# A change to a kernel

A Trainium2 kernel in Tile for eight cores. Each change is traced through the code before it is run; then its result is given, and at the end why.

## The inputs

From the reference program:

~~~python
kernel_name = 'mk_macaron_d1_jaxref_r8_f296b4'
~~~

The reference program's inputs, by name, type and shape, before any split over the cores:

~~~text
L0_attn_x: bfloat16 [4, 512, 128]
L0_attn_wq: bfloat16 [128, 16, 64]
L0_attn_bq: bfloat16 [16, 64]
L0_attn_wk: bfloat16 [128, 16, 64]
L0_attn_bk: bfloat16 [16, 64]
L0_attn_wv: bfloat16 [128, 16, 64]
L0_attn_bv: bfloat16 [16, 64]
L0_attn_wo: bfloat16 [16, 64, 128]
L0_attn_bo: bfloat16 [128]
L0_ffn_gate_w: bfloat16 [128, 8]
L0_ffn_gate_b: bfloat16 [8]
L0_ffn_w1: bfloat16 [8, 128, 512]
L0_ffn_b1: bfloat16 [8, 512]
L0_ffn_w2: bfloat16 [8, 512, 128]
L0_ffn_b2: bfloat16 [8, 128]
L0_ffn_ln_g: bfloat16 [128]
L0_ffn_ln_b: bfloat16 [128]
~~~

## The kernel

This version passes the check below.

~~~python
import concourse.bass as bass
from concourse import mybir
from concourse.libnrt import get_dma_mask_from_physical, logical_to_physical_core_id
AF = mybir.ActivationFunctionType
OP = mybir.AluOpType
BF = mybir.dt.bfloat16
F32 = mybir.dt.float32
ET = mybir.EngineType
EPS_LN = 1e-5
EPS_Z = 1e-6
TEMP = 0.9
NE = 8
def input_shard_spec():
    return {"L0_attn_x": ("core_a", ("core_b", "hbm"), None), "L0_attn_wo": (("core_b", "hbm"), None, None)}
def _route(arm, rank):
    lg = arm.logical
    node = arm.node_id_4
    me = logical_to_physical_core_id(lg, node, trn_type="TRN2")
    dst = logical_to_physical_core_id(lg - lg % 8 + rank, node, trn_type="TRN2")
    mask = get_dma_mask_from_physical(me, dst)
    return dict(pid=dst % 8, routing_id=arm.pa.rid, dma_engine_mask=mask), bin(mask).count("1")
def kernel(tc, ins, outs):
    nc = tc.nc
    V, S, G, T = nc.vector, nc.scalar, nc.gpsimd, nc.tensor
    out = outs[0]
    ins = {k: v[tuple(slice(None) for _ in v.shape)] for k, v in ins.items()}
    nosync = mybir.DependencyInfo(mybir.DependencyClass.NoSync, mybir.DependencyReason.DATA)
    def behind(i, after):
        tc.add_manual_dep(i.ins, after.ins.name, nosync, reason="issue order")
    with (
        tc.sbuf_pool(name="const", bufs=1) as cp,
        tc.sbuf_pool(name="work", bufs=4) as wp,
        tc.sbuf_pool(name="small", bufs=6) as sp,
        tc.psum_pool(name="big", bufs=4) as pbig,
        tc.psum_pool(name="py", bufs=2) as py,
        tc.psum_pool(name="pf", bufs=1) as pf,
        tc.psum_pool(name="pm", bufs=1) as pm,
    ):
        def row_bc(ap, n, p=128):
            return ap.rearrange("(o d) -> o d", o=1).to_broadcast([p, n])
        def ctile(shape, dt, name):
            return cp.tile(shape, dt, name=name)
        x0 = ctile([128, 2, 128], BF, "x0")
        w1s = ctile([128, NE, 512], BF, "w1s")
        w1 = ctile([128, NE, 512], BF, "w1")
        w2 = ctile([128, NE, 4, 128], BF, "w2")
        gwb = ctile([128, 8], BF, "gwb")
        g0b = ctile([128, 8], BF, "g0b")
        b2sb = ctile([8, 128], BF, "b2sb")
        lng_b = ctile([128, 128], BF, "lng_b")
        lnb_b = ctile([128, 128], BF, "lnb_b")
        bo_b = ctile([128, 128], BF, "bo_b")
        bq_r = ctile([64, 128], BF, "bq_r")
        mone = ctile([128, 1], F32, "mone")
        bkv = ctile([128, 512], BF, "bkv")
        wk = ctile([128, 1024], BF, "wk")
        wv = ctile([128, 1024], BF, "wv")
        wq = ctile([128, 1024], BF, "wq")
        wo = ctile([128, 2, 128], BF, "wo")
        wtile = ctile([128, 512], BF, "wtile")
        idf = ctile([128, 128], F32, "idf")
        idb = ctile([128, 128], BF, "idb")
        mt = ctile([128, 128], BF, "mt")
        mhalf = ctile([128, 1], F32, "mhalf")
        xn = ctile([128, 4, 128], F32, "xn")
        ones = ctile([128, 128], BF, "ones")
        dum = ctile([128, 1], F32, "dum")
        gw = ctile([128, 8], F32, "gw")
        gp = ctile([128, 128], F32, "gp")
        lnb_h = ctile([128, 128], F32, "lnb_h")
        ind = ctile([64, 4, 128], BF, "ind")
        selz = ctile([16, 8, 2, 64], BF, "selz")
        ksb = ctile([128, 2, 8, 16], BF, "ksb")
        kvp = ctile([128, 2, 4, 136], BF, "kvp")
        kvr = ctile([128, 2, 4, 136], BF, "kvr")
        kv2 = ctile([128, 2, 2, 128], F32, "kv2")
        kvs = ctile([128, 2, 128], BF, "kvs")
        w2s = ctile([128, 2, 2, 128], BF, "w2s")
        gath = ctile([128, 2, 8, 128], BF, "gath")
        x1 = ctile([128, 2, 128], F32, "x1")
        x2 = ctile([128, 2, 128], F32, "x2")
        x1b = ctile([128, 2, 128], F32, "x1b")
        xo = ctile([128, 2, 128], BF, "xo")
        xaT = ctile([128, 2, 128], BF, "xaT")
        km = ctile([128, 2, 1024], BF, "km")
        vv = ctile([128, 2, 1024], BF, "vv")
        qm = ctile([128, 2, 8, 128], BF, "qm")
        qz = ctile([128, 2, 8, 128], BF, "qz")
        W2 = ctile([128, 2, 8, 128], BF, "W2")
        late = [G.memset(bkv[:], 1.0), G.memset(bq_r[:], 1.0)]
        P = nc.sync
        def ld_w1(e):
            P.dma_start(out=w1s[:, e:e + 2], in_=ins["L0_ffn_w1"][e:e + 2].rearrange("e d f -> d e f"))
        def ld_w2(e):
            P.dma_start(out=w2[:, e:e + 2], in_=ins["L0_ffn_w2"][e:e + 2].rearrange("e (p j) d -> p e j d", j=4))
        P.dma_start(out=x0[:], in_=ins["L0_attn_x"].rearrange("b p d -> p b d"))
        ld_w1(0)
        P.dma_start(out=w1[127:128], in_=ins["L0_ffn_b1"].rearrange("(o e) f -> o e f", o=1))
        ld_w1(2)
        ld_w2(0)
        ld_w1(4)
        ld_w2(2)
        ld_w1(6)
        ld_w2(4)
        P.dma_start(out=b2sb[:], in_=ins["L0_ffn_b2"])
        ld_w2(6)
        P.dma_start(out=lng_b[:], in_=row_bc(ins["L0_ffn_ln_g"], 128))
        P.dma_start(out=lnb_b[:], in_=row_bc(ins["L0_ffn_ln_b"], 128))
        P.dma_start(out=wk[:], in_=ins["L0_attn_wk"].rearrange("f h d -> f (h d)"))
        P.dma_start(out=bkv[0:33:32], in_=ins["L0_attn_bk"].rearrange("(a h) d -> a (h d)", a=2))
        P.dma_start(out=bkv[64:97:32], in_=ins["L0_attn_bv"].rearrange("(a h) d -> a (h d)", a=2))
        P.dma_start(out=wv[:], in_=ins["L0_attn_wv"].rearrange("f h d -> f (h d)"))
        P.dma_start(out=bo_b[:], in_=row_bc(ins["L0_attn_bo"], 128))
        P.dma_start(out=wq[:], in_=ins["L0_attn_wq"].rearrange("f h d -> f (h d)"))
        bq_f = ins["L0_attn_bq"].rearrange("(c t) d -> c (t d)", t=2)
        P.dma_start(out=bq_r[0:4, :], in_=bq_f[0:4])
        P.dma_start(out=bq_r[32:36, :], in_=bq_f[4:8])
        P.dma_start(out=wo[:], in_=ins["L0_attn_wo"].rearrange("(c t) m f -> (t m) c f", t=2))
        class Blk:
            pass
        last_pow = [None]
        def rstd(mv):
            ve = sp.tile([128, 1], F32, name="ve")
            V.tensor_scalar(ve[:], mv[:, 1:2], EPS_LN, None, op0=OP.add)
            r = sp.tile([128, 1], F32, name="rstd")
            last_pow[0] = G.tensor_tensor(r[:], ve[:], mhalf[:], op=OP.pow)
            return r
        def stats(xap):
            st = sp.tile([128, 6], F32, name="st")
            V.bn_stats(st[:], xap)
            mv = sp.tile([128, 2], F32, name="mv")
            V.bn_aggr(mv[:], st[:])
            return mv, rstd(mv)
        def prep(e, act):
            ps = pbig.tile([128, 512], F32, name="big")
            T.matmul(ps[:], mt[:], w1s[:, e, :], start=True, stop=True)
            if act:
                S.copy(w1[0:127, e], ps[0:127])
            else:
                V.tensor_copy(w1[0:127, e], ps[0:127])
        def normed(k, i, xb, mv, r):
            V.tensor_scalar(xn[:, i, 0:127], xb[:, 0:127], mv[:, 0:1], r[:], op0=OP.subtract, op1=OP.mult)
            k.tp = pm.tile([128, 128], F32, name="m")
            T.transpose(k.tp[:], xn[:, i], idf[:])
            k.xT = wp.tile([128, 128], BF, name="xT")
            V.tensor_copy(k.xT[:], k.tp[:])
            k.xTf = wp.tile([128, 128], F32, name="xTf")
            S.copy(k.xTf[:], k.tp[:])
        def gates(k):
            lg = pm.tile([128, 8], F32, name="m")
            T.matmul(lg[:], k.xTf[:], gw[:], start=True, stop=True)
            yield
            u = sp.tile([128, 8], F32, name="u")
            V.tensor_copy(u[:], lg[:])
            yield
            mx = sp.tile([128, 8], F32, name="mx")
            V.max(mx[:], u[:])
            yield
            a = sp.tile([128, 8], F32, name="a")
            V.scalar_tensor_tensor(a[:], u[:], mx[:, 0:1], u[:], op0=OP.subtract, op1=OP.add)
            yield
            w = sp.tile([128, 8], F32, name="w")
            V.tensor_scalar(w[:], a[:], mx[:, 1:2], None, op0=OP.subtract)
            th = sp.tile([128, 8], F32, name="th")
            S.activation(th[:], w[:], AF.Tanh, scale=0.5 / TEMP)
            yield
            kh = sp.tile([128, 8], F32, name="kh")
            V.tensor_scalar(kh[:], u[:], mx[:, 1:2], 0.5, op0=OP.is_ge, op1=OP.mult)
            yield
            k.p = sp.tile([128, 8], F32, name="p")
            V.scalar_tensor_tensor(k.p[:], th[:], 1.0, kh[:], op0=OP.add, op1=OP.mult)
            k.acc = wp.tile([128, 128], F32, name="acc")
            yield
        def up(k, e):
            k.h = getattr(k, "h", {})
            hps = pbig.tile([128, 4, 128], F32, name="big")
            for j in range(4):
                T.matmul(hps[:, j], w1[:, e, :].rearrange("d (p j) -> d j p", j=4)[:, j, :], k.xT[:], start=True, stop=True, skip_group_check=True)
            k.h[e] = wp.tile([128, 4, 128], BF, name="hT")
            return S.activation(k.h[e][:], hps[:], AF.Gelu)
        def down(k, e, first):
            y = py.tile([128, 128], F32, name="y")
            for j in range(4):
                T.matmul(y[:], k.h[e][:, j], w2[:, e, j], start=(j == 0), stop=(j == 3))
            if first:
                V.tensor_scalar(k.acc[:], y[:], k.p[:, e:e + 1], None, op0=OP.mult)
            else:
                V.scalar_tensor_tensor(k.acc[:], y[:], k.p[:, e:e + 1], k.acc[:], op0=OP.mult, op1=OP.add)
        def pT(k):
            ptp = pm.tile([8, 128], F32, name="m")
            T.transpose(ptp[:], k.p[:], idf[:])
            k.pT = sp.tile([8, 128], BF, name="pT")
            V.tensor_copy(k.pT[:], ptp[:])
        def bias2(k):
            yb = py.tile([128, 128], F32, name="y")
            T.matmul(yb[:], k.pT[:], b2sb[:], start=True, stop=True)
            V.tensor_tensor(k.acc[:], yb[:], k.acc[:], op=OP.add)
        def finish(k, xres, dst):
            xb2 = wp.tile([128, 128], F32, name="xb2")
            G.tensor_tensor(xb2[:], xres, lnb_h[:], op=OP.add)
            mv, r = stats(k.acc[:])
            t = wp.tile([128, 128], F32, name="t")
            V.scalar_tensor_tensor(t[:], k.acc[:], mv[:, 0:1], gp[:], op0=OP.subtract, op1=OP.mult)
            yield
            V.scalar_tensor_tensor(dst, t[:], r[:], xb2[:], op0=OP.mult, op1=OP.add)
        def ln2(b):
            mv, r = stats(x1[:, b])
            G.tensor_tensor(x1b[:, b], x1[:, b], bo_b[:], op=OP.add)
            yield
            xnb = wp.tile([128, 128], BF, name="xnb")
            V.tensor_scalar(xnb[:], x1[:, b], mv[:, 0:1], r[:], op0=OP.subtract, op1=OP.mult)
            yield
            tp = pm.tile([128, 128], BF, name="m")
            T.transpose(tp[:], xnb[:], idb[:])
            V.tensor_copy(xaT[:, b], tp[:])
            yield
        def chain1(k, b):
            yield from finish(k, x0[:, b], x1[:, b])
            yield from ln2(b)
        def exps(ps):
            e = wp.tile([128, 512], BF, name="e")
            S.activation(e[:], ps, AF.Exp, bias=mone[:])
            return e
        def phi(dst, ps, e):
            V.scalar_tensor_tensor(dst, e[:], 1.0, ps, op0=OP.min, op1=OP.max)
        def kvmm(b, gs):
            pss = []
            for g in gs:
                ps = pbig.tile([128, 512], F32, name="big")
                pss.append(ps)
                n = 2 if g < 2 else 1
                T.matmul(ps[:], ones[32 * g:32 * g + n, :], bkv[32 * g:32 * g + n, :], start=True, stop=False, tile_position=(32 * g, 0), skip_group_check=True)
            for i, g in enumerate(gs):
                h = slice((g % 2) * 512, (g % 2) * 512 + 512)
                T.matmul(pss[i][:], xaT[:, b], (wk, wv)[g // 2][:, h], start=False, stop=True, skip_group_check=True)
            return pss
        def qmm(b):
            pss = []
            for h in range(2):
                ps = pbig.tile([128, 4, 128], F32, name="big")
                pss.append(ps)
                T.matmul(ps[:], bq_r[32 * h:32 * h + 5, :], ind[32 * h:32 * h + 5], start=True, stop=False, tile_position=(32 * h, 0), skip_group_check=True)
            for h in range(2):
                for c in range(4 * h, 4 * h + 4):
                    T.matmul(pss[h][:, c % 4], wq[:, c * 128:(c + 1) * 128], xaT[:, b], start=False, stop=True, skip_group_check=True)
            return [ps[:].rearrange("p c t -> p (c t)") for ps in pss]
        def qdst(b, h):
            return qm[:, b, 4 * h:4 * h + 4].rearrange("p c t -> p (c t)")
        def half(h):
            return slice(512 * h, 512 * h + 512)
        def kvacc(b):
            kvps = [py.tile([128, 4, 128], F32, name="y") for h in range(2)]
            for c in range(8):
                s = slice(c * 128, (c + 1) * 128)
                T.matmul(kvps[c // 4][:, c % 4], vv[:, b, s], km[:, b, s], start=True, stop=True, skip_group_check=True)
            ksp = pm.tile([128, 8], F32, name="m")
            for c in range(8):
                T.matmul(ksp[:, c:c + 1], km[:, b, c * 128:(c + 1) * 128], ones[:, 0:1], start=True, stop=True, skip_group_check=True)
            for h in range(2):
                V.tensor_copy(kvp[0:64, b, 2 * h:2 * h + 2, 0:128].rearrange("p q (c d) -> p q c d", c=2), kvps[h][0:64, :, 0:64].rearrange("p (q c) d -> p q c d", q=2))
                S.copy(kvp[64:128, b, 2 * h:2 * h + 2, 0:128].rearrange("p q (c d) -> p q c d", c=2), kvps[h][64:128, :, 64:128].rearrange("p (q c) d -> p q c d", q=2))
            V.tensor_copy(kvp[:, b, :, 128:136], ksp[:].unsqueeze(1).to_broadcast([128, 4, 8]))
        def kvsend(cc, b):
            for arm in tc.SwitchCoreId([ET.Pool], n=256):
                rank = arm.logical % 8
                tot = 0
                for d in (1, 2, 3, 0):
                    q = (rank + d) % 4
                    rt, n = _route(arm, rank // 4 * 4 + q)
                    tot += n
                    cc.remote_dma(kvr[:, b, rank % 4], kvp[:, b, q], remote_sem=cc.sems[b], **rt)
                cc.wait_inc(cc.sems[b], tot, acquire=[kvr[:, b]])
        def ksums(b):
            for t in range(2):
                r = slice(64 * t, 64 * t + 64)
                with nc.allow_low_precision("bf16 matmul operand"):
                    V.tensor_reduce(ksb[r, b].rearrange("p c h -> p (c h)")[:, t:127 + t:18], kvr[r, b, :, 128:136].rearrange("p s c -> p c s"), axis=mybir.AxisListType.X, op=OP.add)
        def kvsum(b):
            V.tensor_tensor(kv2[:, b], kvr[:, b, 0:2, 0:128], kvr[:, b, 2:4, 0:128], op=OP.add)
            V.tensor_tensor(kvs[:, b], kv2[:, b, 0], kv2[:, b, 1], op=OP.add)
        def w2mm(b):
            w2p = pm.tile([128, 2, 128], F32, name="m")
            for c in range(2):
                for t in range(2):
                    r = slice(64 * t, 64 * t + 64)
                    T.matmul(w2p[r, c], kvs[r, b, 64 * c:64 * c + 64], wo[r, c], start=True, stop=True, tile_position=(64 * t, 64 * t), skip_group_check=True)
            S.copy(w2s[:, b], w2p[:])
        def w2send(cc, b):
            for arm in tc.SwitchCoreId([ET.Pool], n=256):
                rank = arm.logical % 8
                tot = 0
                for d in (1, 2, 3, 0):
                    rt, n = _route(arm, rank // 4 * 4 + (rank + d) % 4)
                    tot += n
                    cc.remote_dma(W2[:, b, 2 * (rank % 4):2 * (rank % 4) + 2], w2s[:, b], remote_sem=cc.sems[4 + b], **rt)
                cc.wait_inc(cc.sems[4 + b], tot, acquire=[W2[:, b]])
        def zfac(b):
            den = pm.tile([128, 16], F32, name="m")
            for c in range(8):
                T.matmul(den[:], qm[:, b, c], ksb[:, b, c], start=(c == 0), stop=(c == 7))
            yield
            de = sp.tile([128, 16], F32, name="de")
            V.tensor_scalar(de[:], den[:], EPS_Z, None, op0=OP.add)
            z = sp.tile([128, 16], F32, name="z")
            V.reciprocal(z[:], de[:])
            zp = pm.tile([16, 128], F32, name="m")
            T.transpose(zp[:], z[:], idf[:])
            yield
            zT = sp.tile([16, 128], BF, name="zT")
            V.tensor_copy(zT[:], zp[:])
            zrs = []
            for h in range(2):
                zr = pbig.tile([128, 4, 128], F32, name="big")
                for c in range(4 * h, 4 * h + 4):
                    T.matmul(zr[:, c % 4], selz[:, c].rearrange("p t d -> p (t d)"), zT[:], start=True, stop=True, skip_group_check=True)
                zrs.append(zr)
            yield
            for h in range(2):
                V.tensor_tensor(qz[:, b, 4 * h:4 * h + 4], qm[:, b, 4 * h:4 * h + 4], zrs[h][:], op=OP.mult)
                yield
        def attn_out(b):
            at = py.tile([128, 128], F32, name="y")
            for c in range(8):
                T.matmul(at[:], qz[:, b, c], W2[:, b, c], start=(c == 0), stop=(c == 7))
            V.tensor_tensor(x2[:, b], at[:], x1b[:, b], op=OP.add)
        def run(g):
            for _ in g:
                pass
        def fill(n):
            ps = pf.tile([128, 512], F32, name="f")
            for _ in range(n):
                T.matmul(ps[:], wtile[:, 0:128], wtile[:], start=True, stop=True, skip_group_check=True)
        def step(g, n=1):
            for _ in range(n):
                next(g, None)
        with tc.manual_schedule(engines={ET.DVE, ET.Activation, ET.PE}):
            V.memset(idf[:], 0.0)
            i0 = G.affine_select(out=idf[:], in_=idf[:], pattern=[[-1, 128]], compare_op=OP.not_equal, fill=1.0, base=0, channel_multiplier=1)
            V.memset(wtile[:], 0.0)
            V.memset(dum[:], 0.0)
            S.activation(dum[:], dum[:], AF.Gelu)
            V.memset(mhalf[:], -0.5)
            V.memset(xn[:, :, 127:128], 1.0)
            V.memset(ones[:], 1.0)
            V.memset(g0b[:], 0.0)
            V.memset(mone[:], -1.0)
            V.tensor_copy(idb[:], idf[:])
            i1 = G.affine_select(out=mt[:], in_=idb[:], pattern=[[0, 128]], compare_op=OP.not_equal, fill=-1.0, base=-127, channel_multiplier=1)
            behind(G.dma_start(out=gwb[0:127], in_=ins["L0_ffn_gate_w"][0:127, :]), i0)
            behind(G.dma_start(out=g0b[0:127], in_=ins["L0_ffn_gate_w"][127:128, :].to_broadcast([127, 8])), i0)
            behind(G.dma_start(out=gwb[127:128], in_=ins["L0_ffn_gate_b"].rearrange("(o e) -> o e", o=1)), i0)
            V.memset(gath[:], 0.0)
            with tc.collective(replica_groups=[list(range(8))], shared_outs=[kvr[:], W2[:], gath[:]], sems=6) as cc:
                fill(9)
                kA, kB = Blk(), Blk()
                mA, rA = stats(x0[:, 0])
                mB, rB = stats(x0[:, 1])
                for m in late:
                    behind(m, last_pow[0])
                behind(G.memset(selz[:], 1.0), last_pow[0])
                G.affine_select(out=selz[:], in_=selz[:], pattern=[[-2, 8], [-1, 2], [0, 64]], compare_op=OP.is_equal, fill=0.0, base=0, channel_multiplier=1)
                behind(G.memset(ksb[:], 0.0), last_pow[0])
                behind(G.memset(ind[:], 1.0), last_pow[0])
                for g in (0, 32):
                    G.affine_select(out=ind[g:g + 4], in_=ind[g:g + 4], pattern=[[-1, 4], [0, 128]], compare_op=OP.is_equal, fill=0.0, base=0, channel_multiplier=1)
                prep(0, True)
                prep(1, True)
                normed(kA, 0, x0[:, 0], mA, rA)
                normed(kB, 1, x0[:, 1], mB, rB)
                V.tensor_tensor(gw[:], gwb[:], g0b[:], op=OP.subtract)
                gA, gB = gates(kA), gates(kB)
                chA, chB = chain1(kA, 0), chain1(kB, 1)
                seq = [(kA, 0), (kA, 1), (kB, 0), (kA, 2), (kB, 1)] + [(kA, e) for e in range(3, 8)] + [(kB, e) for e in range(2, 8)]
                def ffn(seq, hooks):
                    done = set()
                    LA = 2
                    for i in range(len(seq) + LA):
                        if i < len(seq):
                            up(*seq[i])
                        for f in hooks.get(i, ()):
                            f()
                        if i >= LA:
                            k, e = seq[i - LA]
                            down(k, e, id(k) not in done)
                            done.add(id(k))
                def consts():
                    V.tensor_scalar(gp[:], lng_b[:], 0.5, None, op0=OP.mult)
                    V.tensor_scalar(lnb_h[:], lnb_b[:], 0.5, None, op0=OP.mult)
                hooks = {}
                def hook(i, *fs):
                    hooks.setdefault(i, []).extend(fs)
                hook(0, lambda: prep(2, False), lambda: step(gA), lambda: step(gB))
                hook(1, lambda: prep(3, True), lambda: [step(g) for _ in range(6) for g in (gA, gB)])
                hook(2, lambda: prep(4, False))
                hook(3, lambda: prep(5, True))
                hook(4, lambda: prep(6, False))
                hook(6, lambda: prep(7, False))
                hook(7, lambda: consts())
                hook(8, lambda: pT(kA), lambda: pT(kB))
                hook(10, lambda: bias2(kA))
                hook(12, lambda: step(chA))
                hook(13, lambda: bias2(kB))
                hook(14, lambda: step(chA))
                hook(16, lambda: step(chA))
                hook(17, lambda: step(chA))
                ffn(seq, hooks)
                ka = kvmm(0, (0, 1))
                va = kvmm(0, (2, 3))
                eka = [exps(ka[h][:]) for h in range(2)]
                for h in range(2):
                    S.copy(vv[:, 0, half(h)], va[h][:])
                step(chB)
                phi(km[:, 0, half(0)], ka[0][:], eka[0])
                step(chB)
                phi(km[:, 0, half(1)], ka[1][:], eka[1])
                fill(6)
                kvacc(0)
                kvsend(cc, 0)
                step(chB)
                fill(1)
                qa = qmm(0)
                eqa = [exps(qa[h]) for h in range(2)]
                step(chB)
                kb = kvmm(1, (0, 1))
                ekb = [exps(kb[h][:]) for h in range(2)]
                fill(2)
                phi(qdst(0, 0), qa[0], eqa[0])
                phi(qdst(0, 1), qa[1], eqa[1])
                vb = kvmm(1, (2, 3))
                ksums(0)
                kvsum(0)
                zA = zfac(0)
                step(zA)
                w2mm(0)
                w2send(cc, 0)
                for h in range(2):
                    S.copy(vv[:, 1, half(h)], vb[h][:])
                fill(2)
                step(zA)
                phi(km[:, 1, half(0)], kb[0][:], ekb[0])
                fill(1)
                step(zA)
                phi(km[:, 1, half(1)], kb[1][:], ekb[1])
                step(zA, 2)
                fill(2)
                kvacc(1)
                kvsend(cc, 1)
                fill(2)
                attn_out(0)
                kA, kB = Blk(), Blk()
                mA, rA = stats(x2[:, 0])
                qb = qmm(1)
                eqb = [exps(qb[h]) for h in range(2)]
                phi(qdst(1, 0), qb[0], eqb[0])
                fill(5)
                normed(kA, 2, x2[:, 0], mA, rA)
                phi(qdst(1, 1), qb[1], eqb[1])
                gA = gates(kA)
                zB = zfac(1)
                fA, fB = finish(kA, x2[:, 0], xo[:, 0]), finish(kB, x2[:, 1], xo[:, 1])
                def store(b):
                    for arm in tc.SwitchCoreId([ET.Pool], n=256):
                        rank = arm.logical % 8
                        rt, n = _route(arm, 0)
                        cc.remote_dma(gath[:, b, rank], xo[:, b], remote_sem=cc.sems[2 + b], **rt)
                        if b == 1 and rank == 0:
                            tot = 0
                            me = logical_to_physical_core_id(arm.logical, arm.node_id_4, trn_type="TRN2")
                            for s in range(8):
                                src = logical_to_physical_core_id(arm.logical + s, arm.node_id_4, trn_type="TRN2")
                                tot += bin(get_dma_mask_from_physical(src, me)).count("1")
                            for i in range(2):
                                cc.wait_inc(cc.sems[2 + i], tot, acquire=[gath[:, i]])
                hooks = {}
                def frontB():
                    kB.mv, kB.r = stats(x2[:, 1])
                hook(1, lambda: run(gA), lambda: ksums(1), lambda: kvsum(1))
                hook(2, lambda: w2mm(1), lambda: w2send(cc, 1), lambda: step(zB))
                hook(3, lambda: step(zB, 2), lambda: pT(kA))
                hook(4, lambda: step(zB, 2), lambda: bias2(kA))
                hook(5, lambda: attn_out(1))
                hook(5, lambda: frontB())
                hook(7, lambda: normed(kB, 3, x2[:, 1], kB.mv, kB.r))
                hook(8, lambda: run(gB2()))
                hook(11, lambda: step(fA))
                hook(13, lambda: step(fA), lambda: store(0), lambda: pT(kB))
                hook(14, lambda: bias2(kB))
                def gB2():
                    return gates(kB)
                seq = [(kA, e) for e in range(8)] + [(kB, e) for e in range(8)]
                ffn(seq, hooks)
                run(fB)
                store(1)
        o = out.rearrange("b (q p) d -> b p q d", q=4)
        for b in range(2):
            for a in range(2):
                (nc.sync, nc.scalar)[a].dma_start(out=o[2 * a + b], in_=gath[:, b, 4 * a:4 * a + 4])
~~~

## The check

Each version is built for the chip and then run in the instruction-level simulator with its race detector on. The run must end, and the outputs must be finite and agree with the reference within bounds. A version can fail by a data race, a semaphore race, a deadlock, NaN or inf, wrong values, a read of memory that it has not written, or a refusal by the build. The simulator fills memory that was never written with NaN and refuses most reads of bytes that still belong to an earlier tile. Tile gives a tile its slot at its first write; tiles of one tag take their slots in the order in which the code first writes them, while other ready work may be reordered; a deadlock over slots is found when the kernel is built.

## Change 1, to the kernel above

~~~diff
--- before.py
+++ after.py
@@ -171,6 +171,34 @@
             V.scalar_tensor_tensor(k.p[:], th[:], 1.0, kh[:], op0=OP.add, op1=OP.mult)
             k.acc = wp.tile([128, 128], F32, name="acc")
             yield
+        def gates2(ka, kb):
+            bc = lambda ap: ap.to_broadcast([128, 2, 8])
+            lg = pm.tile([128, 2, 8], F32, name="m")
+            for i, k in enumerate((ka, kb)):
+                T.matmul(lg[:, i], k.xTf[:], gw[:], start=True, stop=True, skip_group_check=True)
+            u = sp.tile([128, 2, 8], F32, name="u2")
+            V.tensor_copy(u[:], lg[:])
+            yield
+            mx = sp.tile([128, 2, 8], F32, name="mx2")
+            for i in range(2):
+                V.max(mx[:, i], u[:, i])
+            t2 = sp.tile([128, 2, 8], F32, name="t2")
+            V.tensor_tensor(t2[:], u[:], bc(mx[:, :, 1:2]), op=OP.subtract)
+            t1 = sp.tile([128, 2, 8], F32, name="t1")
+            V.tensor_tensor(t1[:], u[:], bc(mx[:, :, 0:1]), op=OP.subtract)
+            w = sp.tile([128, 2, 8], F32, name="w2")
+            V.tensor_tensor(w[:], t1[:], t2[:], op=OP.add)
+            th = sp.tile([128, 2, 8], F32, name="th2")
+            S.activation(th[:], w[:], AF.Tanh, scale=0.5 / TEMP)
+            kh = sp.tile([128, 2, 8], F32, name="kh2")
+            V.tensor_scalar(kh[:], t2[:], 0.0, 0.5, op0=OP.is_ge, op1=OP.mult)
+            yield
+            p = sp.tile([128, 2, 8], F32, name="p2")
+            V.scalar_tensor_tensor(p[:], th[:], 1.0, kh[:], op0=OP.add, op1=OP.mult)
+            for i, k in enumerate((ka, kb)):
+                k.p = p[:, i]
+                k.acc = wp.tile([128, 128], F32, name="acc")
+            yield
         def up(k, e):
             k.h = getattr(k, "h", {})
             hps = pbig.tile([128, 4, 128], F32, name="big")
@@ -198,20 +226,34 @@
         def finish(k, xres, dst):
             xb2 = wp.tile([128, 128], F32, name="xb2")
             G.tensor_tensor(xb2[:], xres, lnb_h[:], op=OP.add)
-            mv, r = stats(k.acc[:])
+            st = sp.tile([128, 6], F32, name="st")
+            V.bn_stats(st[:], k.acc[:])
+            yield
+            mv = sp.tile([128, 2], F32, name="mv")
+            V.bn_aggr(mv[:], st[:])
+            yield
+            r = rstd(mv)
             t = wp.tile([128, 128], F32, name="t")
             V.scalar_tensor_tensor(t[:], k.acc[:], mv[:, 0:1], gp[:], op0=OP.subtract, op1=OP.mult)
             yield
             V.scalar_tensor_tensor(dst, t[:], r[:], xb2[:], op0=OP.mult, op1=OP.add)
+            yield
         def ln2(b):
-            mv, r = stats(x1[:, b])
+            st = sp.tile([128, 6], F32, name="st")
+            V.bn_stats(st[:], x1[:, b])
             G.tensor_tensor(x1b[:, b], x1[:, b], bo_b[:], op=OP.add)
+            yield
+            mv = sp.tile([128, 2], F32, name="mv")
+            V.bn_aggr(mv[:], st[:])
+            yield
+            r = rstd(mv)
             yield
             xnb = wp.tile([128, 128], BF, name="xnb")
             V.tensor_scalar(xnb[:], x1[:, b], mv[:, 0:1], r[:], op0=OP.subtract, op1=OP.mult)
             yield
             tp = pm.tile([128, 128], BF, name="m")
             T.transpose(tp[:], xnb[:], idb[:])
+            yield
             V.tensor_copy(xaT[:, b], tp[:])
             yield
         def chain1(k, b):
@@ -223,23 +265,26 @@
             return e
         def phi(dst, ps, e):
             V.scalar_tensor_tensor(dst, e[:], 1.0, ps, op0=OP.min, op1=OP.max)
-        def kvmm(b, gs):
+        def kvbias(gs):
             pss = []
             for g in gs:
                 ps = pbig.tile([128, 512], F32, name="big")
                 pss.append(ps)
                 n = 2 if g < 2 else 1
                 T.matmul(ps[:], ones[32 * g:32 * g + n, :], bkv[32 * g:32 * g + n, :], start=True, stop=False, tile_position=(32 * g, 0), skip_group_check=True)
-            for i, g in enumerate(gs):
+            return pss
+        def kvmain(b, gs, pss):
+            for ps, g in zip(pss, gs):
                 h = slice((g % 2) * 512, (g % 2) * 512 + 512)
-                T.matmul(pss[i][:], xaT[:, b], (wk, wv)[g // 2][:, h], start=False, stop=True, skip_group_check=True)
-            return pss
-        def qmm(b):
+                T.matmul(ps[:], xaT[:, b], (wk, wv)[g // 2][:, h], start=False, stop=True, skip_group_check=True)
+        def qbias():
             pss = []
             for h in range(2):
                 ps = pbig.tile([128, 4, 128], F32, name="big")
                 pss.append(ps)
                 T.matmul(ps[:], bq_r[32 * h:32 * h + 5, :], ind[32 * h:32 * h + 5], start=True, stop=False, tile_position=(32 * h, 0), skip_group_check=True)
+            return pss
+        def qmain(b, pss):
             for h in range(2):
                 for c in range(4 * h, 4 * h + 4):
                     T.matmul(pss[h][:, c % 4], wq[:, c * 128:(c + 1) * 128], xaT[:, b], start=False, stop=True, skip_group_check=True)
@@ -257,8 +302,9 @@
             for c in range(8):
                 T.matmul(ksp[:, c:c + 1], km[:, b, c * 128:(c + 1) * 128], ones[:, 0:1], start=True, stop=True, skip_group_check=True)
             for h in range(2):
-                V.tensor_copy(kvp[0:64, b, 2 * h:2 * h + 2, 0:128].rearrange("p q (c d) -> p q c d", c=2), kvps[h][0:64, :, 0:64].rearrange("p (q c) d -> p q c d", q=2))
-                S.copy(kvp[64:128, b, 2 * h:2 * h + 2, 0:128].rearrange("p q (c d) -> p q c d", c=2), kvps[h][64:128, :, 64:128].rearrange("p (q c) d -> p q c d", q=2))
+                for t in range(2):
+                    r = slice(64 * t, 64 * t + 64)
+                    S.copy(kvp[r, b, 2 * h:2 * h + 2, 0:128].rearrange("p q (c d) -> p q c d", c=2), kvps[h][r, :, 64 * t:64 * t + 64].rearrange("p (q c) d -> p q c d", q=2))
             V.tensor_copy(kvp[:, b, :, 128:136], ksp[:].unsqueeze(1).to_broadcast([128, 4, 8]))
         def kvsend(cc, b):
             for arm in tc.SwitchCoreId([ET.Pool], n=256):
@@ -310,14 +356,19 @@
             V.tensor_copy(zT[:], zp[:])
             zrs = []
             for h in range(2):
-                zr = pbig.tile([128, 4, 128], F32, name="big")
+                if b == 1 and h == 1:
+                    yield
+                zr = pf.tile([128, 4, 128], F32, name="f") if b else pbig.tile([128, 4, 128], F32, name="big")
                 for c in range(4 * h, 4 * h + 4):
                     T.matmul(zr[:, c % 4], selz[:, c].rearrange("p t d -> p (t d)"), zT[:], start=True, stop=True, skip_group_check=True)
                 zrs.append(zr)
-            yield
-            for h in range(2):
-                V.tensor_tensor(qz[:, b, 4 * h:4 * h + 4], qm[:, b, 4 * h:4 * h + 4], zrs[h][:], op=OP.mult)
-                yield
+                if b == 1:
+                    V.tensor_tensor(qz[:, b, 4 * h:4 * h + 4], qm[:, b, 4 * h:4 * h + 4], zrs[h][:], op=OP.mult)
+            yield
+            if b == 0:
+                for h in range(2):
+                    V.tensor_tensor(qz[:, b, 4 * h:4 * h + 4], qm[:, b, 4 * h:4 * h + 4], zrs[h][:], op=OP.mult)
+                    yield
         def attn_out(b):
             at = py.tile([128, 128], F32, name="y")
             for c in range(8):
@@ -351,7 +402,7 @@
             behind(G.dma_start(out=gwb[127:128], in_=ins["L0_ffn_gate_b"].rearrange("(o e) -> o e", o=1)), i0)
             V.memset(gath[:], 0.0)
             with tc.collective(replica_groups=[list(range(8))], shared_outs=[kvr[:], W2[:], gath[:]], sems=6) as cc:
-                fill(9)
+                fill(6)
                 kA, kB = Blk(), Blk()
                 mA, rA = stats(x0[:, 0])
                 mB, rB = stats(x0[:, 1])
@@ -365,10 +416,13 @@
                     G.affine_select(out=ind[g:g + 4], in_=ind[g:g + 4], pattern=[[-1, 4], [0, 128]], compare_op=OP.is_equal, fill=0.0, base=0, channel_multiplier=1)
                 prep(0, True)
                 prep(1, True)
+                V.tensor_tensor(gw[:], gwb[:], g0b[:], op=OP.subtract)
+                fill(1)
                 normed(kA, 0, x0[:, 0], mA, rA)
+                prep(2, True)
                 normed(kB, 1, x0[:, 1], mB, rB)
-                V.tensor_tensor(gw[:], gwb[:], g0b[:], op=OP.subtract)
-                gA, gB = gates(kA), gates(kB)
+                prep(3, False)
+                gAB = gates2(kA, kB)
                 chA, chB = chain1(kA, 0), chain1(kB, 1)
                 seq = [(kA, 0), (kA, 1), (kB, 0), (kA, 2), (kB, 1)] + [(kA, e) for e in range(3, 8)] + [(kB, e) for e in range(2, 8)]
                 def ffn(seq, hooks):
@@ -389,44 +443,49 @@
                 hooks = {}
                 def hook(i, *fs):
                     hooks.setdefault(i, []).extend(fs)
-                hook(0, lambda: prep(2, False), lambda: step(gA), lambda: step(gB))
-                hook(1, lambda: prep(3, True), lambda: [step(g) for _ in range(6) for g in (gA, gB)])
-                hook(2, lambda: prep(4, False))
-                hook(3, lambda: prep(5, True))
+                hook(0, lambda: step(gAB))
+                hook(1, lambda: step(gAB), lambda: prep(4, False))
+                hook(2, lambda: step(gAB), lambda: prep(5, False))
                 hook(4, lambda: prep(6, False))
-                hook(6, lambda: prep(7, False))
+                hook(5, lambda: prep(7, False))
                 hook(7, lambda: consts())
                 hook(8, lambda: pT(kA), lambda: pT(kB))
                 hook(10, lambda: bias2(kA))
                 hook(12, lambda: step(chA))
-                hook(13, lambda: bias2(kB))
-                hook(14, lambda: step(chA))
-                hook(16, lambda: step(chA))
-                hook(17, lambda: step(chA))
+                hook(13, lambda: step(chA, 2))
+                hook(14, lambda: bias2(kB))
+                hook(15, lambda: step(chA, 2))
+                hook(16, lambda: step(chA, 2))
+                kvA = []
+                hook(17, lambda: kvA.extend(kvbias((0, 1))))
                 ffn(seq, hooks)
-                ka = kvmm(0, (0, 1))
-                va = kvmm(0, (2, 3))
-                eka = [exps(ka[h][:]) for h in range(2)]
+                kvA += kvbias((2, 3))
+                step(chA, 2)
+                step(chB)
+                step(chA)
+                kvmain(0, (0, 1, 2, 3), kvA)
+                eka = [exps(kvA[h][:]) for h in range(2)]
                 for h in range(2):
-                    S.copy(vv[:, 0, half(h)], va[h][:])
+                    S.copy(vv[:, 0, half(h)], kvA[2 + h][:])
+                step(chB, 4)
+                phi(km[:, 0, half(0)], kvA[0][:], eka[0])
+                step(chB, 2)
+                phi(km[:, 0, half(1)], kvA[1][:], eka[1])
+                fill(2)
+                qa = qmain(0, qbias())
+                eqa = [exps(qa[h]) for h in range(2)]
                 step(chB)
-                phi(km[:, 0, half(0)], ka[0][:], eka[0])
-                step(chB)
-                phi(km[:, 0, half(1)], ka[1][:], eka[1])
-                fill(6)
                 kvacc(0)
                 kvsend(cc, 0)
+                kb = kvbias((0, 1))
                 step(chB)
-                fill(1)
-                qa = qmm(0)
-                eqa = [exps(qa[h]) for h in range(2)]
+                phi(qdst(0, 0), qa[0], eqa[0])
                 step(chB)
-                kb = kvmm(1, (0, 1))
+                kvmain(1, (0, 1), kb)
                 ekb = [exps(kb[h][:]) for h in range(2)]
-                fill(2)
-                phi(qdst(0, 0), qa[0], eqa[0])
                 phi(qdst(0, 1), qa[1], eqa[1])
-                vb = kvmm(1, (2, 3))
+                vb = kvbias((2, 3))
+                kvmain(1, (2, 3), vb)
                 ksums(0)
                 kvsum(0)
                 zA = zfac(0)
@@ -435,28 +494,31 @@
                 w2send(cc, 0)
                 for h in range(2):
                     S.copy(vv[:, 1, half(h)], vb[h][:])
-                fill(2)
+                fill(1)
                 step(zA)
                 phi(km[:, 1, half(0)], kb[0][:], ekb[0])
-                fill(1)
                 step(zA)
                 phi(km[:, 1, half(1)], kb[1][:], ekb[1])
-                step(zA, 2)
-                fill(2)
                 kvacc(1)
                 kvsend(cc, 1)
-                fill(2)
+                step(zA, 2)
+                qb = qmain(1, qbias())
+                eqb = [exps(qb[h]) for h in range(2)]
+                fill(1)
                 attn_out(0)
+                phi(qdst(1, 0), qb[0], eqb[0])
                 kA, kB = Blk(), Blk()
                 mA, rA = stats(x2[:, 0])
-                qb = qmm(1)
-                eqb = [exps(qb[h]) for h in range(2)]
-                phi(qdst(1, 0), qb[0], eqb[0])
-                fill(5)
+                phi(qdst(1, 1), qb[1], eqb[1])
+                ksums(1)
+                zB = zfac(1)
+                step(zB)
+                fill(2)
                 normed(kA, 2, x2[:, 0], mA, rA)
-                phi(qdst(1, 1), qb[1], eqb[1])
+                kvsum(1)
+                w2mm(1)
+                w2send(cc, 1)
                 gA = gates(kA)
-                zB = zfac(1)
                 fA, fB = finish(kA, x2[:, 0], xo[:, 0]), finish(kB, x2[:, 1], xo[:, 1])
                 def store(b):
                     for arm in tc.SwitchCoreId([ET.Pool], n=256):
@@ -474,16 +536,17 @@
                 hooks = {}
                 def frontB():
                     kB.mv, kB.r = stats(x2[:, 1])
-                hook(1, lambda: run(gA), lambda: ksums(1), lambda: kvsum(1))
-                hook(2, lambda: w2mm(1), lambda: w2send(cc, 1), lambda: step(zB))
-                hook(3, lambda: step(zB, 2), lambda: pT(kA))
-                hook(4, lambda: step(zB, 2), lambda: bias2(kA))
-                hook(5, lambda: attn_out(1))
+                hook(1, lambda: step(gA, 2), lambda: step(zB))
+                hook(2, lambda: run(gA), lambda: step(zB), lambda: pT(kA))
+                hook(3, lambda: step(zB, 2))
+                hook(4, lambda: attn_out(1), lambda: bias2(kA))
                 hook(5, lambda: frontB())
-                hook(7, lambda: normed(kB, 3, x2[:, 1], kB.mv, kB.r))
-                hook(8, lambda: run(gB2()))
-                hook(11, lambda: step(fA))
-                hook(13, lambda: step(fA), lambda: store(0), lambda: pT(kB))
+                hook(6, lambda: normed(kB, 3, x2[:, 1], kB.mv, kB.r))
+                hook(7, lambda: run(gB2()))
+                hook(10, lambda: step(fA))
+                hook(11, lambda: step(fA, 2))
+                hook(12, lambda: pT(kB))
+                hook(13, lambda: step(fA), lambda: store(0))
                 hook(14, lambda: bias2(kB))
                 def gB2():
                     return gates(kB)
~~~

### Trace

1. Hunks, in order.
- `gates2`: both blocks' gates in one chain; one pm tile `lg` [128,2,8], new sp tags u2, mx2, t2, t1, w2, th2, kh2, p2; `k.p` becomes a view.
- `finish`/`ln2`: statistics split by extra yields; same tags.
- `kvmm` becomes `kvbias`/`kvmain`, `qmm` becomes `qbias`/`qmain`; pbig tiles live longer.
- `kvacc`: both half copies of `kvps` move to ScalarE.
- `zfac`: for b=1 the `zr` tiles come from pf (tag "f", one slot), one half at a time.
- Front: fills cut, preps 2 and 3 moved ahead of the first `ffn`, `gw` subtract moved up.
- First `ffn` hooks and the attention middle are reordered.
- `zfac(1)`, `ksums(1)`, `kvsum(1)`, `w2mm(1)` move ahead of the second `ffn`; its hooks are renumbered.

2. `gates2` values. `t2 = u - mx1`, `t1 = u - mx0`, so `w = 2u - mx0 - mx1`, the old argument of Tanh up to rounding. `t2 >= 0` is the old `u >= mx1`. The two `start=True` matmuls write columns 0–7 and 8–15 of one bank. The Trainium skill's PSUM page says that the second `first_mm` clears bits and not data, and neither group accumulates, so both results stay. The DVE operands come from SBUF except the copy out of `lg`, which has one PSUM input. Legal.

3. Is `k.p` set before use? `gAB` steps at hooks 0, 1, 2; the third sets `p` and `acc`. The first `down` is at i=2, after that trip's hooks. `pT` at hook 8 slices the view. Closed by `for f in hooks.get(i, ())` standing before `if i >= LA`.

4. Is w1 ready? Preps 0–3 are before `ffn`; 4 at hook 1, 5 at 2, 6 at 4, 7 at 5. `up(kA,4)` is i=6, `up(kA,7)` is i=9. In time.

5. Counting `chain1` segments: finish has s1 bn_stats, s2 aggr, s3 rstd and `t`, s4 dst; ln2 has s5 bn_stats, s6 aggr, s7 rstd, s8 xnb, s9 transpose, s10 copy. chA: hook 12 gives 1, hook 13 gives 3, hook 15 gives 5, hook 16 gives 7, then 9, then 10 before `kvmain(0, ...)`. `down(kA,7)` is seq[9], at i=11, so s1 at hook 12 sees the whole sum. chB: 1, 5, 7, 8, 9, 10, the tenth before `kvmain(1, (0, 1), kb)`. The operands are written before they are read.

6. pbig, four slots. `kvbias((0,1))` at i=17, where no `up` remains, then `kvbias((2,3))`: four live. ScalarE copies free two and the phis free the others. `qa` plus `kb` makes four; both `qa` phis precede `vb`, giving `kb` plus `vb`, four. The `vv` copies free `vb`, and the first `kb` phi comes before the two `zr` of zA: three. Then `qb`, two, after the zA multiplies are emitted. No excess.

7. pf for b=1: `zr` h=0 is read by the multiply emitted directly after it; then comes a yield, then h=1. Each reader stands directly behind its writer, so the single slot turns over.

8. pm has `bufs=1`, and every tile in it is named "m": one slot. The four pools take 4+2+1+1 = 8 banks, so "m" has no second bank. First the zA place: `step(zA)` writes `den`; `w2mm(0)` then wants the slot while `den` is unread. Its reader, `V.tensor_scalar(de[:], den[:], ...)`, comes in the next zA step. On VectorE nothing between needs w2p, since w2p is read by `S.copy(w2s[:, b], w2p[:])`. VectorE reaches `de`, frees the slot, and the PE goes on. This place closes.

9. The new zB place, in written order:
- `ksums(1)`, `zB = zfac(1)`, `step(zB)`: the PE writes `den` into the one "m" slot and the generator stops at its first `yield`. The `de` read is not yet emitted.
- `fill(2)` touches only "f".
- `normed(kA, 2, ...)`: VectorE writes `xn`; `k.tp = pm.tile(..., name="m")`; `T.transpose(k.tp[:], ...)`; then `V.tensor_copy(k.xT[:], k.tp[:])`.

Can the transpose get the slot? It needs `den` released, which takes `de` on VectorE. The next `step(zB)` is at hook 1: `step(gA, 2), lambda: step(zB)`. So on VectorE the `k.xT` copy stands before `de`.

10. Does anything let VectorE reach `de` first? `tc.manual_schedule(engines={ET.DVE, ET.Activation, ET.PE})` names both VectorE and the PE, so their order is read as the written one. VectorE waits at the `k.xT` copy for the transpose; the transpose waits for the slot of `den`; `den` waits for `de`, queued behind the `k.xT` copy. This is a closed cycle, independent of timing. Between lie also `kvsum(1)`, the "m" tile of `w2mm(1)`, and `gates(kA)`'s `lg` copy at hook 1, all ahead of `de`.

11. Before the change the first `step(zB)` was at hook 2, after `normed`, the gates and `w2mm(1)`, and `step(zB, 2)` at hook 3 read `den` before `pT(kA)` asked for "m". The move opened the cycle.

12. Remaining places. `kvacc`'s ScalarE copies write 64-partition halves to the same partitions they read. fA: s1 at hook 10, after `down(kA,7)` at i=9; s2 and s3 at hook 11; s4 at hook 13 before `store(0)`. `attn_out(1)` at hook 4 follows the last zB multiply at hook 3. These are consistent.

13. Weighing: no value, race or space fault appeared. The pm cycle of steps 9 and 10 holds on every schedule that keeps the written VectorE order, and slot cycles are found at the build. The forecast is a deadlock over the one "m" slot, between `den` of `zfac(1)` and `k.tp` of `normed(kA, 2, ...)`.

Verdict before the run: it deadlocks (chance of passing: 5 in 100).

### Result

The version deadlocked.

~~~text
concourse.bass_interp.DeadlockException: Deadlock detected!
Tile m_4627 (needed by I-4628, InstMatmult from kernel.py::144) is waiting for a slot of tag 'm' (without tag= or offset=, a tile's tag is its name) of pool 'pm' (bufs=1); all of that tag's slots are held by m_4614.
If the tiles on a line above must be live at the same time, raise bufs= for their tag or give some of them another tag.
Core 0, ins I-4630, InstTensorCopy from kernel.py::146 deadlocked waiting for instruction I-4628, InstMatmult from kernel.py::144 to complete in instruction I-4630
Core 0, ins I-4632, InstTensorCopy from kernel.py::148 deadlocked waiting for instruction I-4630, InstTensorCopy from kernel.py::146 to complete in instruction I-4632
Core 0, ins I-4633, InstTensorTensor from kernel.py::325 deadlocked waiting for instruction I-4630, InstTensorCopy from kernel.py::146 to start in instruction I-4633
Core 0, ins I-4634, InstTensorTensor from kernel.py::326 deadlocked waiting for instruction I-4633, InstTensorTensor from kernel.py::325 to complete in instruction I-4634
Core 0, ins I-4636, InstMatmult from kernel.py::332 deadlocked waiting for instruction I-4634, InstTensorTensor from kernel.py::326 to complete in instruction I-4636
Core 0, ins I-4636, InstMatmult from kernel.py::332 deadlocked waiting for instruction I-4628, InstMatmult from kernel.py::144 to start in instruction I-4636
Core 0, ins I-4637, InstMatmult from kernel.py::332 deadlocked waiting for instruction I-4634, InstTensorTensor from kernel.py::326 to complete in instruction I-4637
Core 0, ins I-4637, InstMatmult from kernel.py::332 deadlocked waiting for instruction I-4628, InstMatmult from kernel.py::144 to start in instruction I-4637
Core 0, ins I-4637, InstMatmult from kernel.py::332 deadlocked waiting for instruction I-4636, InstMatmult from kernel.py::332 to start in instruction I-4637
Core 0, ins I-4638, InstMatmult from kernel.py::332 deadlocked waiting for i
~~~

## Trying a fix

Steps 9 and 10 found this: m_4627, written by I-4628 at line 144, is `k.tp`; m_4614 is `den`; I-4630 is the `k.xT` copy. The repair tried here puts `de` before that copy. Moving the `yield` in `zfac` does so and keeps `den` early, for zA too.

~~~diff
--- before.py
+++ after.py
@@ -345,9 +345,9 @@
             for c in range(8):
                 T.matmul(den[:], qm[:, b, c], ksb[:, b, c], start=(c == 0), stop=(c == 7))
-            yield
             de = sp.tile([128, 16], F32, name="de")
             V.tensor_scalar(de[:], den[:], EPS_Z, None, op0=OP.add)
             z = sp.tile([128, 16], F32, name="z")
             V.reciprocal(z[:], de[:])
+            yield
             zp = pm.tile([16, 128], F32, name="m")
             T.transpose(zp[:], z[:], idf[:])
~~~

`de` now directly follows `den` on VectorE, so the slot is free for `k.tp`, `w2p` and `lg`. The number of segments is unchanged; `zp` is written at hook 1 after the `u` copy and read by `zT` at hook 2 before `pT(kA)`. `de` and `z` have six slots each. The operands of `den` are all queued earlier. What remains is a fault after this point that the deadlock hid; none shows in the counts. Chance of passing: 88 in 100.

The patched version passed the check.

The pass confirms the cause and that no second fault stood behind it in the check; the patched version was not run on a chip. The patch cures the slot cycle and keeps `den` early. For b=1 VectorE now waits for `den` before the `xn` write of `normed(kA, 2, ...)`. For zA the VectorE order is unchanged, as no VectorE line stood between `den` and `de`. No other place needs mending.

## Why change 1 failed

A slot is handed to the next tile of its tag only once the earlier tile's readers are done. A reader written behind an instruction of its own engine that waits, directly or through another engine, for that same slot can never run when that engine keeps the written order. The rule comes from the code (`bufs=1`, `tc.manual_schedule`) and the message.

On a chip. The build stops while the instructions are being ordered, so no program exists and nothing reaches a chip.

The trace in hindsight. The forecast was right, and steps 9 and 10 decided it. Step 1 is wrong in two details that decide nothing: of the two half copies in `kvacc` only the lower one moves, since the upper was an `S.copy` already, and the call `zB = zfac(1)` already stood ahead of the second `ffn`, so only its first step moves there. The message does not tie m_4614 to a line, but `den` is the "m" tile written and still unread at that point, and the patched version, which puts its reader ahead of the `k.xT` copy, passed. That pass settles steps 2 to 7 for the simulator, as the lines they weigh remain in it.

To carry over. When a generator that pauses between writing a PSUM tile and reading it is moved earlier under a manual schedule, list every tile of the same tag written before its next step and compare with `bufs`. Where they exceed it, see whether the read stands, on its own engine or through a wait on another, behind an instruction that needs one of the later tiles. If it does, place the pause after the read, or otherwise bring the read ahead of that instruction; if it does not, as for `den` and `w2p` of block 0 in step 8, the slot turns over. The tiles written in the later steps need the same check.
